# Gated cross-attention layers, self-attention and a top-two expert mixture per batch

A Trainium2 kernel in raw Bass, and a series of changes to it. Each change is traced through the code, then its result is given.

The kernel runs 32 batches through five software stages, so one body call works on batches `a` to `e` at once; five calls are peeled, a `Fori` loop follows, and four more calls drain the pipeline. SP issues DMAs, PE does matmuls and transposes into PSUM, ScalarE does exponentials and most of the high fp16 halves, VectorE does the low halves, maxima and normalisation, and GpSimd does memsets, biases and sums. Everything is ordered by hand with semaphores. A `Chain` holds one semaphore and a list of steps, and `after(step, b)` gives the count reached when that step of batch `b` has finished, one increment per step. The context arrives in `ctf`, is split into fp16 parts in `kvA`, is read there by the key and value projections, and is copied on to `kvB`.

## The inputs

The reference program's inputs, by name, type and shape:

~~~text
x: float32 [32, 112, 256]
ctx_768: float32 [32, 375, 192]
g_xattn: float32 [2]
g_ffn: float32 [2]
L0_xattn_Wq: float32 [256, 256]
L0_xattn_Wk: float32 [256, 192]
L0_xattn_Wv: float32 [256, 192]
L0_xattn_Wo: float32 [256, 256]
L0_xattn_bo: float32 [256]
L0_ffn_W: float32 [256, 256]
L0_ffn_b: float32 [256]
L0_ffn_lora_down: float32 [4, 100]
L0_ffn_lora_up: float32 [50, 4]
L0_ffn_down_aux: float32 [100, 256]
L0_ffn_up_aux: float32 [256, 50]
L1_xattn_Wq: float32 [256, 256]
L1_xattn_bq: float32 [256]
L1_xattn_Wk: float32 [192, 256]
L1_xattn_bk: float32 [256]
L1_xattn_Wv: float32 [192, 256]
L1_xattn_bv: float32 [256]
L1_ffn_W_qkv: float32 [256, 768]
L1_ffn_b_qkv: float32 [768]
L1_ffn_W_gate: float32 [256, 8]
L1_ffn_b_gate: float32 [8]
L1_ffn_W_experts: float32 [8, 256, 256]
L1_ffn_b_experts: float32 [8, 256]
~~~

## The kernel

This version passes the check below. Parts that the changes do not touch are left out, as marked.

~~~python
import math
from contextlib import ExitStack
import concourse.bass as bass
from concourse import mybir
F32 = mybir.dt.float32
F16 = mybir.dt.float16
U32 = mybir.dt.uint32
ALU = mybir.AluOpType
ACT = mybir.ActivationFunctionType
AX = mybir.AxisListType
P = 128
SX = 16.0
SW = 256.0
SM = 1024.0
STAGES = 5
SHIFT2 = math.log(16) * 4 * SX ** 2
EPS = 1e-5
DMA = 16
PEEL = 5
class Chain:
    def __init__(self, sem, steps, by=1):
        self.sem, self.steps, self.by = sem, steps.split(), by
    def after(self, step, b):
        return b * (self.by * len(self.steps)) + self.by * (self.steps.index(step) + 1)
def past(b):
    return not (isinstance(b, int) and b < 0)
def flamingo_kernel(nc, x, ctx_T, ctx_n, consts, consts16, k_init, gates, bias_rows, w_lin, lora_downT, down_aux, lora_upT, up_auxT,
                    w_l1v, w_l1qT, w_l1kT, b_l1q, w_qk, w_vg, b_stack, w_exp, b_exp, out):
    NB, LQ, D = x.shape
    _, LKP, NKC, DN = ctx_n.shape
    LK = LKP * NKC
    KD = D // P
    H0, HD0 = 4, D // 4
    H1, HD1 = 16, D // 16
    E = w_exp.shape[2]
    NG = 4
    with ExitStack() as ctx:
        def sb(name, shape, dt=F32):
            return ctx.enter_context(nc.sbuf_tensor(name, shape, dt))
        def pair(name, shape):
            return sb(name + "_hi", shape, F16), sb(name + "_lo", shape, F16)
        def chain(name, steps, by=1):
            return Chain(ctx.enter_context(nc.semaphore(name)), steps, by)
        def sem(name):
            return ctx.enter_context(nc.semaphore(name))
        quad = ctx.enter_context(nc.psum_tensor("quad", [P, 4, 512], F32))
        bankD, bankC, bankB, bankE = (ctx.enter_context(nc.psum_tensor(f"bank{n}", [P, 512], F32)) for n in "DCBE")
# ... lines 48 to 62 left out
        WQ, WK, WV, WO, WF = range(5)
# ... lines 64 to 68 left out
        RANK, UDIM = lora_upT.shape[0], up_auxT.shape[0]
# ... lines 70 to 74 left out
        NQK, NVG = 2 * D, D + E
        wqk, wvg = sb("wqk", [P, KD, NQK]), sb("wvg", [P, KD, NVG])
        wqk_hi, wqk_lo = pair("wqks", [P, KD, NQK])
        wvg_hi, wvg_lo = pair("wvgs", [P, KD, NVG])
        NST = DN + NQK + NVG
        stack_f = sb("stack_f", [2, NST])
        stack_h = sb("stack_h", [2, NST], F16)
        stack = sb("stack", [P, NST], F16)
        b_A = stack[:, 0:DN]
        b_qk = stack[:, DN:DN + NQK]
        b_vg = stack[:, DN + NQK:NST]
        wex = sb("wex", [P, KD, E, D])
        wex_hi, wex_lo = pair("wexs", [P, KD, E, D])
        bex = sb("bex", [P, D])
        bex16 = sb("bex16", [P, D], F16)
        ctf = sb("ctf", [P, KD, LK])
        kvA, kvB = sb("kvA", [P, 3, LK], F16), sb("kvB", [P, 3, LK], F16)
        kc0 = sb("kc0", [P, 2, LK], F16)
        kcA, kcB, kcm = (sb(n, [P, LK], F16) for n in ("kcA", "kcB", "kcm"))
        ctn = sb("ctn", [LKP, NKC, DN])
        k_hi, k_lo = pair("k", [P, KD, LK])
        v0 = sb("v0", [LKP, NKC, H0, HD0 + 1])
        xin, xg = sb("xin", [LQ, D]), sb("xg", [LQ, D])
        x1, x1g = sb("x1", [LQ, D]), sb("x1g", [LQ, D])
        x2, x2g = sb("x2", [LQ, D]), sb("x2g", [LQ, D])
        x3, acc, xout = sb("x3", [LQ, D]), sb("acc", [LQ, D]), sb("xout", [LQ, D])
        ln_st = [sb(f"ln{n}_st", [LQ, 6]) for n in range(4)]
        ln_mv = [sb(f"ln{n}_mv", [LQ, 2]) for n in range(4)]
        ln_ve = [sb(f"ln{n}_ve", [LQ, 1]) for n in range(4)]
        ln_rs = [sb(f"ln{n}_rs", [LQ, 1]) for n in range(4)]
        xn = [sb(f"xn{n}", [LQ, D]) for n in range(4)]
        xT = [pair(f"xT{n}", [P, KD, LQ]) for n in range(4)]
        q_hi, q_lo = pair("q", [P, KD, LQ])
        mx0, m0h = sb("mx0", [LQ, P]), sb("m0h", [P, LQ], F16)
        p0T = sb("p0T", [LKP, 2, NKC, 2, LQ])
        rec0, o0 = sb("rec0", [LQ, H0]), sb("o0", [LQ, D])
        oT_hi, oT_lo = pair("oT", [P, KD, LQ])
        qp_hi, qp_lo = pair("qp", [P, KD, LQ])
        mx1, m1h = sb("mx1", [LQ, 1]), sb("m1h", [P, LQ], F16)
        p1T = sb("p1T", [LKP, NKC, LQ])
        z = sb("z", [P, KD, LQ])
# ... lines 116 to 121 left out
        pick0, pick1, comb = sb("pick0", [LQ, E]), sb("pick1", [LQ, E]), sb("comb", [LQ, E])
        rsg, cgS, cgb, cT = sb("rsg", [LQ, 1]), sb("cgS", [LQ, E]), sb("cgb", [LQ, P]), sb("cT", [P, LQ], F16)
        mx2, m2h = sb("mx2", [LQ, P]), sb("m2h", [P, LQ], F16)
        p2T = sb("p2T", [LQ, 4, 4, LQ])
        p2_hi, p2_lo = pair("p2", [LQ, 4, 4, P])
# ... lines 127 to 168 left out
        def at(i):
            return [i - s if 0 <= i - s < NB else None for s in range(STAGES)]
        def iterations(eng, body):
            for i in range(PEEL):
                body(*at(i))
            with eng.Fori(PEEL, NB) as i:
                body(i, i - 1, i - 2, i - 3, i - 4)
            for i in range(NB, NB + STAGES - 1):
                body(*at(i))
        @block.sync
        def _(sp):
# ... lines 180 to 185 left out
            def load_ctx_T(b):
                if past(b - 1):
                    sp.wait_ge(ctT[0].sem, ctT[0].after("lo", b - 1))
                    sp.wait_ge(ctT[1].sem, ctT[1].after("lo", b - 1))
                sp.dma_start(ctf[:], ctx_T[b]).then_inc(ct_in.sem, DMA)
            def load_ctx_n(c):
                if past(c - 1):
                    sp.wait_ge(zs.sem, zs.after("ps", c - 1))
                sp.dma_start(ctn[:], ctx_n[c]).then_inc(cn_in.sem, DMA)
            def load_x(b):
                if past(b - 1):
                    sp.wait_ge(xg_s.sem, xg_s.after("sum", b - 1))
                    sp.wait_ge(ln[0].sem, ln[0].after("xn", b - 1))
                sp.dma_start(xin[:], x[b]).then_inc(x_in.sem, DMA)
# ... lines 200 to 208 left out
            def copy_A_to_B(a):
                sp.wait_ge(ctT[0].sem, ctT[0].after("lo", a))
                sp.wait_ge(ctT[1].sem, ctT[1].after("lo", a))
                if past(a - 1):
                    sp.wait_ge(copyBC.sem, copyBC.after("m", a - 1))
                sp.dma_start(kvB[:], kvA[:]).then_inc(copyAB.sem, DMA)
            def store(d):
                sp.wait_ge(fin.sem, fin.after("sum", d))
                sp.dma_start(out[d], xout[:]).then_inc(stored.sem, DMA)
# ... lines 218 to 228 left out
            def body(a, b, c, d, e, more):
                A, B, C, DD, EE = (v is not None for v in (a, b, c, d, e))
                if A: load_x(a)
                if C: load_ctx_n(c)
                if A and more: load_ctx_T(a + 1)
                if B: copy_B_to_C(b)
                if A: copy_A_to_B(a)
                if EE: store(e)
# ... lines 237 to 245 left out
        def _(pe):
            mm = pe.matmul
            def group(o, terms):
                for n, (w, m) in enumerate(terms):
                    last = mm(o, w, m, start=(n == 0), stop=(n == len(terms) - 1))
                return last
            def three(wh, wl, mh, ml):
                return [(wh, mh), (wh, ml), (wl, mh)]
# ... lines 254 to 265 left out
            pe.wait_ge(prep, PREP)
            pe.wait_ge(prep_pool, POOL_PREP)
            pe.wait_ge(loads[0], 7 * DMA)
            def kv_terms(w, cols, keys, stationary_w):
                wh, wl = lin_hi[:, w, :, cols], lin_lo[:, w, :, cols]
                xh, xl, xs = kvA[:, 0, keys], kvA[:, 1, keys], kvA[:, 2, keys]
                terms = [(wh[:, 0], xh), (wh[:, 0], xl), (wl[:, 0], xh), (wh[:, 1], xs), (wl[:, 1], xs)]
                return terms if stationary_w else [(m, w) for w, m in terms]
            def project_k(a):
                pe.wait_ge(ctT[0].sem, ctT[0].after("lo", a))
                pe.wait_ge(ctT[1].sem, ctT[1].after("lo", a))
                if past(a - 1):
                    pe.wait_ge(st0[0].sem, st0[0].after("exp", a - 1))
# ... lines 279 to 281 left out
            def project_v(a):
                if past(a - 1):
                    pe.wait_ge(st0[1].sem, st0[1].after("exp", a - 1))
                for c in range(NKC):
                    last = group(quad[0:LKP, 2 + c // 2, c % 2 * D:(c % 2 + 1) * D],
                                 kv_terms(WV, slice(0, D), slice(c * LKP, (c + 1) * LKP), False))
                last.then_inc(vps.sem, 1)
            def norm_T(n, b, bank, free, step, fb):
                pe.wait_ge(ln[n].sem, ln[n].after("xn", b))
                if past(fb):
                    pe.wait_ge(free.sem, free.after(step, fb))
                for c in range(KD):
                    last = pe.transpose(bank[:, c * LQ:(c + 1) * LQ], xn[n][:, c * P:(c + 1) * P], ident[0:LQ, 0:LQ])
                last.then_inc(xTs[n].sem, 1)
# ... lines 296 to 303 left out
            def scores0(b):
                pe.wait_ge(qs.sem, qs.after("hi", b))
                pe.wait_ge(kps.sem, kps.after("lo", b))
                pe.wait_ge(vps.sem, vps.after("copy", b))
                if past(b - 3):
                    pe.wait_ge(st2[1].sem, st2[1].after("exp", b - 3))
# ... lines 310 to 314 left out
            def max0_T(b):
                pe.wait_ge(sh0[0].sem, sh0[0].after("max", b))
                pe.wait_ge(sh0[1].sem, sh0[1].after("max", b))
                pe.wait_ge(qs.sem, qs.after("lo", b))
                pe.transpose(bankB[:, 0:LQ], mx0[:], ident[0:LQ, 0:LQ]).then_inc(mt0.sem, 1)
# ... lines 320 to 332 left out
            def values0(b):
                pe.wait_ge(st0[0].sem, st0[0].after("exp", b))
                pe.wait_ge(st0[1].sem, st0[1].after("exp", b))
                for h in range(H0):
                    last = group(bankB[0:LQ, h * (HD0 + 1):(h + 1) * (HD0 + 1)],
                                 [(p0T[:, h % 2, c, h // 2, :], v0[:, c, h, :]) for c in range(NKC)])
                last.then_inc(pv0.sem, 1)
            def out0_T(b):
                pe.wait_ge(pv0.sem, pv0.after("norm", b))
                for c in range(KD):
                    last = pe.transpose(bankB[:, c * LQ:(c + 1) * LQ], o0[:, c * P:(c + 1) * P], ident[0:LQ, 0:LQ])
                last.then_inc(ot_s.sem, 1)
            def project_o(b):
                pe.wait_ge(ot_s.sem, ot_s.after("lo", b))
                group(bankB[0:LQ, 0:D], [t for c in range(KD) for t in three(
                    oT_hi[:, c, :], oT_lo[:, c, :], lin_hi[:, WO, c, :], lin_lo[:, WO, c, :])]).then_inc(wo_s.sem, 1)
            def ffn0(c_):
                pe.wait_ge(xTs[1].sem, xTs[1].after("lo", c_))
                h, l = xT[1]
                group(bankB[0:LQ, 0:D], [t for c in range(KD) for t in three(
                    h[:, c, :], l[:, c, :], lin_hi[:, WF, c, :], lin_lo[:, WF, c, :])]).then_inc(f0_s.sem, 1)
# ... lines 354 to 361 left out
            def scores1(c_):
                pe.wait_ge(qps.sem, qps.after("lo", c_))
                pe.wait_ge(copyBC.sem, copyBC.after("m", c_))
                group(bankC[0:LQ, 0:LK], [(qp_hi[:, 0, :], kc0[:, 0, :]), (qp_hi[:, 1, :], kcA[:])]).then_inc(sh1.sem, 1)
            def max1_T(c_):
                pe.wait_ge(sh1.sem, sh1.after("max", c_))
                pe.transpose(bankC[0:1, 0:LQ], mx1[:], ident[0:LQ, 0:LQ]).then_inc(mt1.sem, 1)
# ... lines 369 to 383 left out
            def out1(c_):
                pe.wait_ge(zs.sem, zs.after("copy", c_))
                group(bankC[0:LQ, 0:D + 1], [(z[:, c, :], wv1[:, c, :]) for c in range(KD)]).then_inc(o1_s.sem, 1)
# ... lines 387 to 401 left out
            def scores2(d, a, b):
                pe.wait_ge(qk_s.sem, qk_s.after("khi", d))
                if a is not None:
                    pe.wait_ge(kps.sem, kps.after("lo", a))
                    pe.wait_ge(vps.sem, vps.after("copy", a))
                elif b is not None:
                    pe.wait_ge(st0[0].sem, st0[0].after("exp", b))
# ... lines 409 to 417 left out
            def max2_T(d):
                pe.wait_ge(sh2.sem, sh2.after("max_b", d))
                pe.wait_ge(acc_s.sem, acc_s.after("sum", d))
                pe.transpose(bankD[:, 0:LQ], mx2[:], ident[0:LQ, 0:LQ]).then_inc(mt2.sem, 1)
# ... lines 422 to 455 left out
            def combine_T(d):
                pe.wait_ge(gate_s.sem, gate_s.after("bias", d))
                pe.wait_ge(qk_s.sem, qk_s.after("klo", d))
                pe.transpose(bankD[:, 0:LQ], cgb[:], ident[0:LQ, 0:LQ]).then_inc(cT_s.sem, 1)
            def expert_bias(d):
                pe.wait_ge(cT_s.sem, cT_s.after("copy", d))
                mm(bankD[0:LQ, 0:D], cT[:], bex16[:], start=True, stop=True).then_inc(cb_s.sem, 1)
            def body(a, b, c, d, e):
                A, B, C, DD, EE = (v is not None for v in (a, b, c, d, e))
                if EE: values2(e)
                if B: norm_T(0, b, bankB, f0_s, "x2", b - 1)
                if DD: norm_T(3, d, bankD, pv2, "norm", d - 1)
                if B: project_q(b)
                if DD: project_qk(d)
                if B: scores0(b)
                if DD: project_vg(d)
                if C: norm_T(2, c, bankC, o1_s, "x3", c - 1)
                if DD: experts(0, d)
                if B: max0_T(b)
                if C: query_keys(c)
                if B: scores0_T(0, b)
                if B: scores0_T(1, b)
                if C: scores1(c)
                if DD: experts(1, d)
                if A: project_k(a)
                if C: max1_T(c)
                if DD: combine_T(d)
                if DD: expert_bias(d)
                if A: project_v(a)
                if C: scores1_T(c)
                if B: values0(b)
                if C: sums1(c)
                if B: out0_T(b)
                if DD: scores2(d, a, b)
                if DD: experts(2, d)
                if DD: max2_T(d)
                if C: out1(c)
                if DD: scores2_T(d)
                if B: project_o(b)
                if B: norm_T(1, b, bankB, wo_s, "x1", b)
                if B: ffn0(b)
                if DD: experts(3, d)
            iterations(pe, body)
        @block.scalar
        def _(act):
            act.wait_ge(loads[0], 7 * DMA)
            act.activation(th[:], gate_in[:], ACT.Tanh).then_inc(prep_act, 1)
            def hi(ch, step, b, dst, src, scale, free, fstep, fb):
                act.wait_ge(ch.sem, ch.after(step, b))
                if past(fb):
                    act.wait_ge(free.sem, free.after(fstep, fb))
                act.activation(dst, src, ACT.Copy, scale=scale).then_inc(ch.sem, 1)
            def cols(bank, k, w, rows=P):
                return bank[0:rows, 0:k * w].rearrange("p (k w) -> p k w", k=k)
            def keys_hi(a):
                hi(kps, "ps", a, k_hi[:], quad[:, 0:2, 0:LK], 1 / SW, st0[1], "ps", a - 1)
            def values_copy(a):
                hi(vps, "ps", a, v0[:].rearrange("p c h e -> p (c h) e")[:, :, 0:HD0],
                   quad[0:LKP, 2:4, :].rearrange("p n (w e) -> p (n w) e", e=HD0)[:, 0:NKC * H0, :], 1 / (SX * SW), pv0, "ps",
                   a - 1)
            def max0_copy(b):
                hi(mt0, "ps", b, m0h[:], bankB[:, 0:LQ], 1 / SM, st0[1], "ps", b - 1)
            def exp0(g, b):
                act.wait_ge(st0[g].sem, st0[g].after("ps", b))
                if past(b - 1):
                    act.wait_ge(pv0.sem, pv0.after("ps", b - 1))
                cs = (slice(0, 2), slice(2, 3))[g]
                w = (4, 2)[g] * LQ
                act.activation(p0T[:, :, cs].rearrange("p r c j q -> p r (c j q)"), quad[0:LKP, 2 * g:2 * g + 2, 0:w],
                               ACT.Exp, scale=HD0 ** -0.5 / SX ** 2).then_inc(st0[g].sem, 1)
            def out0_hi(b):
                hi(ot_s, "ps", b, oT_hi[:], cols(bankB, KD, LQ), SX, wo_s, "ps", b - 1)
            def qp_first(c):
                act.wait_ge(qps.sem, qps.after("ps", c))
                if past(c - 1):
                    act.wait_ge(st1.sem, st1.after("ps", c - 1))
                act.activation(m1h[32:33, :], bankC[0:1, LQ:2 * LQ], ACT.Copy, scale=1 / SW).then_inc(qps.sem, 1)
            def max1_copy(c):
                hi(mt1, "ps", c, m1h[0:1, :], bankC[0:1, 0:LQ], 1 / SM, st1, "ps", c - 1)
            def exp1(c):
                act.wait_ge(st1.sem, st1.after("ps", c))
                if past(c - 1):
                    act.wait_ge(zs.sem, zs.after("ps", c - 1))
                act.activation(p1T[:], cols(bankC, NKC, LQ, LKP), ACT.Exp, scale=SX ** -2).then_inc(st1.sem, 1)
            def sums1_copy(c):
                hi(zs, "ps", c, z[:], cols(bankC, KD, LQ), 1.0, o1_s, "ps", c - 1)
            def qk_hi(d):
# ... lines 543 to 548 left out
                act.activation(k2_hi[:], bankD[:, 2 * LQ:4 * LQ].rearrange("p (k w) -> p k w", k=KD), ACT.Copy,
                               scale=1 / SW).then_inc(qk_s.sem, 1)
            def v2_copy(d):
                act.wait_ge(vg_s.sem, vg_s.after("ps", d))
                if past(d - 1):
                    act.wait_ge(pv2.sem, pv2.after("ps", d - 1))
                act.activation(v2_hi[:, :, 0:HD1], bankE[0:LQ, 0:D].rearrange("p (h e) -> p h e", h=H1), ACT.Copy,
                               scale=1 / SW).then_inc(vg_s.sem, 1)
            def gate_exp(d):
                act.wait_ge(vg_s.sem, vg_s.after("negmax", d))
                if past(d - 1):
                    act.wait_ge(gate_s.sem, gate_s.after("recip", d - 1))
                act.activation(eg[:], bankE[0:LQ, D:D + E], ACT.Exp, bias=ng[:], scale=1 / (SX * SW), accum_out=sg[:])\
                    .then_inc(vg_s.sem, 1)
            def max2_copy(d):
                hi(mt2, "ps", d, m2h[:], bankD[:, 0:LQ], 1 / SM, st2[0], "ps", d - 1)
            def exp2(g, d):
# ... lines 566 to 568 left out
                ps = quad[0:LQ, 2 * g:2 * g + 2, 0:4 * LQ].rearrange("p n (i q) -> p n i q", i=4)
                act.activation(p2_hi[:, 2 * g:2 * g + 2, :, 0:LQ], ps, ACT.Exp, scale=HD1 ** -0.5 / SX ** 2)\
                    .then_inc(st2[g].sem, 1)
                act.activation(p2T[:, 2 * g:2 * g + 2].rearrange("p n i q -> p n (i q)"),
                               quad[0:LQ, 2 * g:2 * g + 2, 0:4 * LQ], ACT.Exp, scale=HD1 ** -0.5 / SX ** 2)\
                    .then_inc(st2[g].sem, 1)
            def weigh_experts(j, d):
                act.wait_ge(moe[j].sem, moe[j].after("ps", d))
                act.wait_ge(gate_s.sem, gate_s.after("scaled", d))
                for n in range(2):
                    e = 2 * j + n
                    if past(d - 1):
                        act.wait_ge(moe_sum[j].sem, moe_sum[j].after("odd", d - 1))
                    act.activation(part[:, e, :], bankE[0:LQ, n * D:(n + 1) * D], ACT.Identity, scale=cgS[:, e:e + 1])\
                        .then_inc(moe[j].sem, 1)
            def xT_hi(n, b, bank, free, fstep):
                hi(xTs[n], "ps", b, xT[n][0][:], cols(bank, KD, LQ), SX, free, fstep, b - 1)
            def body(a, b, c, d, e):
                A, B, C, DD, EE = (v is not None for v in (a, b, c, d, e))
                if B: xT_hi(0, b, bankB, qs, "ps")
                if DD: xT_hi(3, d, bankD, moe[NG - 1], "ps")
                if B: hi(qs, "ps", b, q_hi[:], cols(bankB, KD, LQ), 1 / SW, st0[1], "ps", b - 1)
                if DD: qk_hi(d)
                if DD: v2_copy(d)
                if C: xT_hi(2, c, bankC, qps, "ps")
                if DD: gate_exp(d)
                if B: max0_copy(b)
                if C: qp_first(c)
                if C: hi(qps, "first", c, qp_hi[:], cols(bankC, KD, LQ), 1 / SW, st1, "ps", c - 1)
                if DD: weigh_experts(0, d)
                if B: exp0(0, b)
                if B: exp0(1, b)
                if C: max1_copy(c)
                if DD: weigh_experts(1, d)
                if A: keys_hi(a)
                if C: exp1(c)
                if A: values_copy(a)
                if C: sums1_copy(c)
                if B: out0_hi(b)
                if DD: max2_copy(d)
                if DD: weigh_experts(2, d)
                if B: xT_hi(1, b, bankB, f0_s, "ps")
                if DD: exp2(0, d)
                if DD: exp2(1, d)
                if DD: weigh_experts(3, d)
            iterations(act, body)
        @block.vector
        def _(dve):
            ts, stt, tt = dve.tensor_scalar, dve.scalar_tensor_tensor, dve.tensor_tensor
            done = [0]
            def prepared(ins):
                ins.then_inc(prep, 1)
                done[0] += 1
                dve.wait_ge(prep, done[0])
            def split_w(dh, dl, src, scale=SW):
                prepared(ts(dh, src, scale, None, ALU.mult))
                prepared(stt(dl, src, scale, dh, ALU.mult, ALU.subtract))
            dve.wait_ge(prep_pe, 1)
            prepared(dve.tensor_copy(t1[:], quad[0:RANK, 0, 0:D]))
# ... lines 628 to 630 left out
            dve.wait_ge(prep_pe, 3)
            prepared(tt(lin[:, WF], lin[:, WF], quad[:, 2, 0:2 * D].rearrange("p (k n) -> p k n", k=KD), ALU.add))
            split_w(lin_hi[:], lin_lo[:], lin[:])
            dve.wait_ge(prep_pe, 4)
# ... lines 635 to 638 left out
            dve.wait_ge(loads[0], 7 * DMA)
            dve.wait_ge(prep_pool, POOL_PREP)
            prepared(ts(stack_f[:], stack_f[:], SW, None, ALU.mult))
            prepared(dve.tensor_copy(stack_h[:], stack_f[:]))
# ... lines 643 to 645 left out
            prepared(dve.tensor_copy(bex16[:], bex[:]))
            prepared(stt(bex16[64:64 + E, :], bex[64:64 + E, :], 1.0, bex16[64:64 + E, :], ALU.mult, ALU.subtract))
            dve.wait_ge(loads[5], DMA)
            split_w(wex_hi[:], wex_lo[:], wex[:])
            dve.wait_ge(prep_act, 1)
            for n, s in enumerate((1 / (SX * SW), 1 / (SX * SW), 1.0, 1 / (SX * SW), 1.0)):
                prepared(ts(gsc[:, n:n + 1], th[:, min(n, 3):min(n, 3) + 1], s, None, ALU.mult))
            for n in range(3):
                prepared(ts(gbrow[:, n, :], brow[:, n, :], th[:, n:n + 1], None, ALU.mult))
            assert done[0] == PREP, done[0]
            def cols(bank, k, w, rows=P):
                return bank[0:rows, 0:k * w].rearrange("p (k w) -> p k w", k=k)
            def lo(ch, b, dst, src, scale, dst_hi, free, fstep, fb):
                dve.wait_ge(ch.sem, ch.after("hi", b))
                if past(fb):
                    dve.wait_ge(free.sem, free.after(fstep, fb))
                stt(dst, src, scale, dst_hi, ALU.mult, ALU.subtract).then_inc(ch.sem, 1)
            def stats(n, src, ready, step, b):
                dve.wait_ge(ready.sem, ready.after(step, b))
                if past(b - 1):
                    dve.wait_ge(ln[n].sem, ln[n].after("mean_var", b - 1))
                dve.bn_stats(ln_st[n][:], src[:]).then_inc(ln[n].sem, 1)
            def mean_var(n, b):
                dve.wait_ge(ln[n].sem, ln[n].after("stats", b))
                dve.nop(nofuse=True)
                dve.bn_aggr(ln_mv[n][:], ln_st[n][:]).then_inc(ln[n].sem, 1)
            def normalise(n, src, b):
                dve.wait_ge(ln[n].sem, ln[n].after("rstd", b))
                if past(b - 1):
                    dve.wait_ge(xTs[n].sem, xTs[n].after("ps", b - 1))
                ts(xn[n][:], src[:], ln_mv[n][:, 0:1], ln_rs[n][:], ALU.subtract, ALU.mult).then_inc(ln[n].sem, 1)
            def ctxT_lo(n, a):
                r = (slice(0, P), slice(64, P))[n]
                dve.wait_ge(ct_in.sem, ct_in.after("c", a))
                if past(a - 1):
                    dve.wait_ge(copyAB.sem, copyAB.after("c", a - 1))
                lo(ctT[n], a, kvA[r, 1 + n, :], ctf[r, n, :], SX, kvA[r, 2 * n, :], vps, "ps", a - 1)
            def keys_lo(a):
                lo(kps, a, k_lo[:], quad[:, 0:2, 0:LK], 1 / SW, k_hi[:], st0[1], "ps", a - 1)
            def max0(g, b):
                dve.wait_ge(sh0[g].sem, sh0[g].after("ps", b))
                if past(b - 1):
                    dve.wait_ge(mt0.sem, mt0.after("ps", b - 1))
                dve.tensor_reduce(mx0[:].rearrange("p (r j) -> p r j", r=2)[:, :, g], quad[0:LQ, 2 * g:2 * g + 2, 0:LK],
                                  AX.X, ALU.max).then_inc(sh0[g].sem, 1)
            def norm0(b):
                pv = bankB[0:LQ, 0:H0 * (HD0 + 1)].rearrange("p (h e) -> p h e", h=H0)
                dve.wait_ge(pv0.sem, pv0.after("ps", b))
                dve.reciprocal(rec0[:].rearrange("p (h o) -> p h o", o=1), pv[:, :, HD0:HD0 + 1]).then_inc(pv0.sem, 1)
                dve.wait_ge(pv0.sem, pv0.after("recip", b))
                if past(b - 1):
                    dve.wait_ge(ot_s.sem, ot_s.after("ps", b - 1))
                tt(o0[:].rearrange("p (h e) -> p h e", h=H0), pv[:, :, 0:HD0],
                   rec0[:].rearrange("p (h o) -> p h o", o=1).broadcast_to([LQ, H0, HD0]), ALU.mult).then_inc(pv0.sem, 1)
            def out0_lo(b):
                lo(ot_s, b, oT_lo[:], cols(bankB, KD, LQ), SX, oT_hi[:], wo_s, "ps", b - 1)
            def residual(ch, step, b, dst, bank, gate, base, base_s, frees):
                dve.wait_ge(ch.sem, ch.after("gated" if ch is o1_s else "ps", b))
                dve.wait_ge(base_s.sem, base_s.after("sum", b))
                for f, fs in frees:
                    if past(b - 1):
                        dve.wait_ge(f.sem, f.after(fs, b - 1))
                stt(dst[:], bank[0:LQ, 0:D], gate, base[:], ALU.mult, ALU.add).then_inc(ch.sem, 1)
            def max1(c):
                dve.wait_ge(sh1.sem, sh1.after("ps", c))
                if past(c - 1):
                    dve.wait_ge(mt1.sem, mt1.after("ps", c - 1))
                dve.tensor_reduce(mx1[:], bankC[0:LQ, 0:LK], AX.X, ALU.max).then_inc(sh1.sem, 1)
            def recip1(c):
                dve.wait_ge(o1_s.sem, o1_s.after("ps", c))
                dve.reciprocal(rr1[:], bankC[0:LQ, D:D + 1]).then_inc(o1_s.sem, 1)
                dve.wait_ge(o1_s.sem, o1_s.after("recip", c))
                ts(gr1[:], rr1[:], gsc[:, 2:3], None, ALU.mult).then_inc(o1_s.sem, 1)
            def qk_lo(d):
                dve.wait_ge(qk_s.sem, qk_s.after("khi", d))
# ... lines 721 to 728 left out
            def v2_lower(d):
                dve.wait_ge(vg_s.sem, vg_s.after("v", d))
                if past(d - 1):
                    dve.wait_ge(pv2.sem, pv2.after("ps", d - 1))
                stt(v2_lo[:, :, 0:HD1], bankE[0:LQ, 0:D].rearrange("p (h e) -> p h e", h=H1), 1 / SW, v2_hi[:, :, 0:HD1],
                    ALU.mult, ALU.subtract).then_inc(vg_s.sem, 1)
            def probs2_lo(g, d):
                dve.wait_ge(st2[g].sem, st2[g].after("exp", d))
# ... lines 737 to 741 left out
            def gate_negmax(d):
# ... lines 743 to 747 left out
                if past(d - 1):
                    dve.wait_ge(vg_s.sem, vg_s.after("exp", d - 1))
                ts(ng[:], mg[:], -1 / (SX * SW), None, ALU.mult).then_inc(vg_s.sem, 1)
            def gate_max(d):
                dve.wait_ge(vg_s.sem, vg_s.after("exp", d))
                if past(d - 1):
                    dve.wait_ge(gate_s.sem, gate_s.after("pick1", d - 1))
                dve.nop(nofuse=True)
                dve.max(top[:], eg[:]).then_inc(gate_s.sem, 1)
            def gate_index(d):
                dve.wait_ge(gate_s.sem, gate_s.after("top", d))
                dve.nop(nofuse=True)
                dve.max_index(topi[:], top[:], eg[:]).then_inc(gate_s.sem, 1)
            def gate_indexf(d):
                dve.wait_ge(gate_s.sem, gate_s.after("index", d))
                dve.tensor_copy(topf[:], topi[:, 0:2]).then_inc(gate_s.sem, 1)
            def gate_pick(d):
                dve.wait_ge(gate_s.sem, gate_s.after("indexf", d))
                if past(d - 1):
                    dve.wait_ge(gate_s.sem, gate_s.after("comb", d - 1))
                ts(pick0[:], iota, topf[:, 0:1], top[:, 0:1], ALU.is_equal, ALU.mult).then_inc(gate_s.sem, 1)
                ts(pick1[:], iota, topf[:, 1:2], top[:, 1:2], ALU.is_equal, ALU.mult).then_inc(gate_s.sem, 1)
            def gate_combine(d):
                dve.wait_ge(gate_s.sem, gate_s.after("pick1", d))
                if past(d - 1):
                    dve.wait_ge(gate_s.sem, gate_s.after("scaled", d - 1))
                tt(comb[:], pick0[:], pick1[:], ALU.add).then_inc(gate_s.sem, 1)
                dve.reciprocal(rsg[:], sg[:]).then_inc(gate_s.sem, 1)
            def gate_weights(d):
                dve.wait_ge(gate_s.sem, gate_s.after("recip", d))
                if past(d - 1):
                    dve.wait_ge(cT_s.sem, cT_s.after("ps", d - 1))
                ts(cgb[:].rearrange("p (t w) -> p t w", w=32)[:, 0:3, 0:E],
                   comb[:].rearrange("p (t e) -> p t e", t=1).broadcast_to([LQ, 3, E]), rsg[:], gsc[:, 4:5], ALU.mult, ALU.mult).then_inc(gate_s.sem, 1)
            def gate_scaled(d):
                dve.wait_ge(gate_s.sem, gate_s.after("bias", d))
                if past(d - 1):
                    dve.wait_ge(moe[NG - 1].sem, moe[NG - 1].after("odd", d - 1))
                ts(cgS[:], cgb[:, 0:E], 1 / (SX * SW), None, ALU.mult).then_inc(gate_s.sem, 1)
            def max2(d):
                dve.wait_ge(sh2.sem, sh2.after("ps", d))
# ... lines 789 to 794 left out
            def norm2(d):
# ... lines 796 to 798 left out
                dve.wait_ge(pv2.sem, pv2.after("recip", d))
                ts(rec2[:], rec2[:], gsc[:, 4:5], None, ALU.mult).then_inc(pv2.sem, 1)
                dve.wait_ge(pv2.sem, pv2.after("gated", d))
                if past(d - 1):
# ... lines 803 to 806 left out
            def combine_copy(d):
# ... lines 808 to 811 left out
                dve.wait_ge(cT_s.sem, cT_s.after("hi", d))
                stt(cT[32:32 + E, :], bankD[32:32 + E, 0:LQ], 1.0, cT[32:32 + E, :], ALU.mult, ALU.subtract).then_inc(cT_s.sem, 1)
            def start_sum(d):
                dve.wait_ge(cb_s.sem, cb_s.after("ps", d))
                dve.wait_ge(o1_s.sem, o1_s.after("x3", d))
                if past(d - 1):
                    dve.wait_ge(fin.sem, fin.after("sum", d - 1))
                tt(acc[:], bankD[0:LQ, 0:D], x3[:], ALU.add).then_inc(acc_s.sem, 1)
            def xT_lo(n, b, bank, free, fstep):
                lo(xTs[n], b, xT[n][1][:], cols(bank, KD, LQ), SX, xT[n][0][:], free, fstep, b - 1)
            def body(a, b, c, d, e):
                A, B, C, DD, EE = (v is not None for v in (a, b, c, d, e))
                if EE: norm2(e)
                if DD: normalise(3, x3, d)
                if B: normalise(0, xin, b)
                if C: normalise(2, x2, c)
                if B: xT_lo(0, b, bankB, qs, "ps")
                if DD: xT_lo(3, d, bankD, moe[NG - 1], "ps")
                if B: lo(qs, b, q_lo[:], cols(bankB, KD, LQ), 1 / SW, q_hi[:], st0[1], "ps", b - 1)
                if B: max0(0, b)
                if B: max0(1, b)
                if DD: qk_lo(d)
                if DD: v2_lower(d)
                if DD: gate_negmax(d)
                if A: ctxT_lo(0, a)
                if A: ctxT_lo(1, a)
                if C: xT_lo(2, c, bankC, qps, "ps")
                if DD: gate_max(d)
                if DD: gate_index(d)
                if DD: gate_indexf(d)
                if A: stats(0, xin, x_in, "x", a)
                if DD: gate_pick(d)
                if C: lo(qps, c, qp_lo[:], cols(bankC, KD, LQ), 1 / SW, qp_hi[:], st1, "ps", c - 1)
                if DD: gate_combine(d)
                if DD: gate_weights(d)
                if DD: gate_scaled(d)
                if C: max1(c)
                if DD: combine_copy(d)
                if DD: start_sum(d)
                if A: mean_var(0, a)
                if A: keys_lo(a)
                if B: norm0(b)
                if B: out0_lo(b)
                if DD: max2(d)
                if C: recip1(c)
                if C: residual(o1_s, "x3", c, x3, bankC, gr1[:, 0:1], x2g, x2g_s, [(ln[3], "xn"), (acc_s, "sum")])
                if C: stats(3, x3, o1_s, "x3", c)
                if C: mean_var(3, c)
                if B: residual(wo_s, "x1", b, x1, bankB, gsc[:, 0:1], xg, xg_s, [(ln[1], "xn"), (x1g_s, "sum")])
                if B: stats(1, x1, wo_s, "x1", b)
                if B: mean_var(1, b)
                if B: normalise(1, x1, b)
                if B: xT_lo(1, b, bankB, f0_s, "ps")
                if B: residual(f0_s, "x2", b, x2, bankB, gsc[:, 1:2], x1g, x1g_s, [(ln[2], "xn"), (x2g_s, "sum")])
                if B: stats(2, x2, f0_s, "x2", b)
                if B: mean_var(2, b)
                if DD: probs2_lo(0, d)
                if DD: probs2_lo(1, d)
            iterations(dve, body)
        @block.gpsimd
        def _(pool):
            pool.memset(stack[:], 0.0).then_inc(prep_pool, 1)
            pool.memset(mx0[:], 0.0).then_inc(prep_pool, 1)
            pool.memset(mx2[:], 0.0).then_inc(prep_pool, 1)
            pool.memset(m1h[:], 0.0).then_inc(prep_pool, 1)
            pool.memset(cgb[:], 0.0).then_inc(prep_pool, 1)
            pool.memset(v0[:, :, :, HD0:HD0 + 1], 1.0).then_inc(prep_pool, 1)
            pool.memset(v2_hi[:, :, HD1:HD1 + 1], SX).then_inc(prep_pool, 1)
            pool.memset(v2_lo[:, :, HD1:HD1 + 1], 0.0).then_inc(prep_pool, 1)
            pool.memset(p2_hi[:], 0.0).then_inc(prep_pool, 1)
            pool.memset(p2_lo[:], 0.0).then_inc(prep_pool, 1)
            pool.wait_ge(prep_pool, 3)
            pool.memset(mx2[:].rearrange("p (n w) -> p n w", n=4)[:, :, 4:5], -SHIFT2).then_inc(prep_pool, 1)
            pool.wait_ge(prep, PREP)
            def rstd(n, b):
                pool.wait_ge(ln[n].sem, ln[n].after("mean_var", b))
                pool.nop(nofuse=True)
                pool.tensor_scalar(ln_ve[n][:], ln_mv[n][:, 1:2], EPS, None, ALU.add).then_inc(ln[n].sem, 1)
                pool.wait_ge(ln[n].sem, ln[n].after("var_eps", b))
                pool.tensor_tensor(ln_rs[n][:], ln_ve[n][:], minus_half, ALU.pow).then_inc(ln[n].sem, 1)
            def add_bias(dst, src, n, ch, b, ready, step, free, fstep):
                pool.wait_ge(ready.sem, ready.after(step, b))
                if past(b - 1):
                    pool.wait_ge(free.sem, free.after(fstep, b - 1))
                pool.tensor_tensor(dst[:], src[:], gbrow[:, n, :], ALU.add).then_inc(ch.sem, 1)
            def ctxT_hi(n, a):
                pool.wait_ge(ct_in.sem, ct_in.after("c", a))
                if past(a - 1):
                    pool.wait_ge(copyAB.sem, copyAB.after("c", a - 1))
                    pool.wait_ge(vps.sem, vps.after("ps", a - 1))
                pool.nop(nofuse=True)
                pool.tensor_scalar(kvA[:, 2 * n, :], ctf[:, n, :], SX, 0.0, ALU.mult, ALU.add).then_inc(ctT[n].sem, 1)
            def add_experts(j, d):
                before = acc_s if j == 0 else moe_sum[j - 1]
                pool.wait_ge(before.sem, before.after("sum" if j == 0 else "odd", d))
                for n, step in enumerate(("even", "odd")):
                    if n:
                        pool.wait_ge(moe_sum[j].sem, moe_sum[j].after("even", d))
                    pool.wait_ge(moe[j].sem, moe[j].after(step, d))
                    pool.tensor_tensor(acc[:], part[:, 2 * j + n, :], acc[:], ALU.add).then_inc(moe_sum[j].sem, 1)
            def finish(d):
                pool.wait_ge(pv2.sem, pv2.after("norm", d))
                pool.wait_ge(moe_sum[NG - 1].sem, moe_sum[NG - 1].after("odd", d))
                if past(d - 1):
                    pool.wait_ge(stored.sem, stored.after("c", d - 1))
                pool.tensor_tensor(xout[:], o2[:], acc[:], ALU.add).then_inc(fin.sem, 1)
            def body(a, b, c, d, e):
                A, B, C, DD, EE = (v is not None for v in (a, b, c, d, e))
                if EE: finish(e)
                if B: add_bias(xg, xin, 0, xg_s, b, x_in, "x", wo_s, "x1")
                if C: add_bias(x2g, x2, 2, x2g_s, c, f0_s, "x2", o1_s, "x3")
                if A: ctxT_hi(0, a)
                if A: ctxT_hi(1, a)
                if A: rstd(0, a)
                if DD: add_experts(0, d)
                if DD: add_experts(1, d)
                if DD: add_experts(2, d)
                if C: rstd(3, c)
                if B: rstd(1, b)
                if B: add_bias(x1g, x1, 1, x1g_s, b, wo_s, "x1", f0_s, "x2")
                if B: rstd(2, b)
                if DD: add_experts(3, d)
            iterations(pool, body)
PREP = 29
POOL_PREP = 11
_OUT = ((32, 112, 256), "float32")
def kernel(x, ctx_768, g_xattn, g_ffn, L0_xattn_Wq, L0_xattn_Wk, L0_xattn_Wv, L0_xattn_Wo, L0_xattn_bo, L0_ffn_W,
           L0_ffn_b, L0_ffn_lora_down, L0_ffn_lora_up, L0_ffn_down_aux, L0_ffn_up_aux, L1_xattn_Wq, L1_xattn_bq,
           L1_xattn_Wk, L1_xattn_bk, L1_xattn_Wv, L1_xattn_bv, L1_ffn_W_qkv, L1_ffn_b_qkv, L1_ffn_W_gate,
           L1_ffn_b_gate, L1_ffn_W_experts, L1_ffn_b_experts):
    import numpy as np
    import concourse.bacc as bacc
    from concourse.bass_utils import run_bass_kernel_spmd
    f = lambda a: np.ascontiguousarray(np.asarray(a))
    B, LQ, D = x.shape
    LK, DK = ctx_768.shape[1:]
    T = 128
    def rows(w):
        return w.reshape(-1, T, w.shape[1]).transpose(1, 0, 2)
    def dup(w):
        return rows(np.concatenate([w[:DK], w[T:DK]], axis=0))
    ctx = np.asarray(ctx_768)
    ctx_T = np.concatenate([ctx, ctx[:, :, T:DK]], axis=2).transpose(0, 2, 1).reshape(B, 2, T, LK).transpose(0, 2, 1, 3)
    ctx_n = np.zeros((B, LK, 2 * T), np.float32)
    ctx_n[:, :, :DK] = ctx
    ctx_n[:, :, DK] = 1.0
    ctx_n = ctx_n.reshape(B, 3, LK // 3, 2 * T).transpose(0, 2, 1, 3)
    E = L1_ffn_W_gate.shape[1]
    consts = np.zeros((T, T + 4 + E), np.float32)
# ... lines 961 to 966 left out
    LKP = LK // 3
# ... lines 968 to 1013 left out
    args = {n: nc.dram_tensor("in_" + n, v.shape, mybir.dt.from_np(v.dtype), kind="ExternalInput").ap()
            for n, v in arrays.items()}
    out = nc.dram_tensor("out_x", _OUT[0], F32, kind="ExternalOutput").ap()
# ... lines 1017 to 1020 left out
~~~

## The check

Each version is built for the chip and then run in the instruction-level simulator with its race detector on. The run must end, and the outputs must be finite and agree with the reference within bounds. A version can fail by a data race (a PSUM bank conflict among them), a semaphore race, a deadlock, NaN or inf, wrong values, a read of memory that it has not written, or a refusal by the build. The simulator fills memory that was never written with NaN and refuses most reads of bytes that still belong to an earlier tile.

## Change 1, to the kernel above

~~~diff
--- before.py
+++ after.py
@@ -89,6 +89,7 @@
         bex16 = sb("bex16", [P, D], F16)
         ctf = sb("ctf", [P, KD, LK])
         kvA, kvB = sb("kvA", [P, 3, LK], F16), sb("kvB", [P, 3, LK], F16)
+        kvs = sb("kvs", [P, LK], F16)
         kc0 = sb("kc0", [P, 2, LK], F16)
         kcA, kcB, kcm = (sb(n, [P, LK], F16) for n in ("kcA", "kcB", "kcm"))
         ctn = sb("ctn", [LKP, NKC, DN])
@@ -500,6 +501,7 @@
         def _(act):
             act.wait_ge(loads[0], 7 * DMA)
             act.activation(th[:], gate_in[:], ACT.Tanh).then_inc(prep_act, 1)
+            act.wait_ge(prep_pool, POOL_PREP)
             def hi(ch, step, b, dst, src, scale, free, fstep, fb):
                 act.wait_ge(ch.sem, ch.after(step, b))
                 if past(fb):
@@ -507,6 +509,11 @@
                 act.activation(dst, src, ACT.Copy, scale=scale).then_inc(ch.sem, 1)
             def cols(bank, k, w, rows=P):
                 return bank[0:rows, 0:k * w].rearrange("p (k w) -> p k w", k=k)
+            def ctxT_hi(a):
+                act.wait_ge(ct_in.sem, ct_in.after("c", a))
+                if past(a - 1):
+                    act.wait_ge(ctT[1].sem, ctT[1].after("lo", a - 1))
+                act.activation(kvs[64:P, :], ctf[64:P, 1, :], ACT.Copy, scale=SX).then_inc(ctT[1].sem, 1)
             def keys_hi(a):
                 hi(kps, "ps", a, k_hi[:], quad[:, 0:2, 0:LK], 1 / SW, st0[1], "ps", a - 1)
             def values_copy(a):
@@ -585,6 +592,7 @@
                 hi(xTs[n], "ps", b, xT[n][0][:], cols(bank, KD, LQ), SX, free, fstep, b - 1)
             def body(a, b, c, d, e):
                 A, B, C, DD, EE = (v is not None for v in (a, b, c, d, e))
+                if A: ctxT_hi(a)
                 if B: xT_hi(0, b, bankB, qs, "ps")
                 if DD: xT_hi(3, d, bankD, moe[NG - 1], "ps")
                 if B: hi(qs, "ps", b, q_hi[:], cols(bankB, KD, LQ), 1 / SW, st0[1], "ps", b - 1)
@@ -675,11 +683,10 @@
                     dve.wait_ge(xTs[n].sem, xTs[n].after("ps", b - 1))
                 ts(xn[n][:], src[:], ln_mv[n][:, 0:1], ln_rs[n][:], ALU.subtract, ALU.mult).then_inc(ln[n].sem, 1)
             def ctxT_lo(n, a):
-                r = (slice(0, P), slice(64, P))[n]
                 dve.wait_ge(ct_in.sem, ct_in.after("c", a))
                 if past(a - 1):
                     dve.wait_ge(copyAB.sem, copyAB.after("c", a - 1))
-                lo(ctT[n], a, kvA[r, 1 + n, :], ctf[r, n, :], SX, kvA[r, 2 * n, :], vps, "ps", a - 1)
+                lo(ctT[n], a, kvA[:, 1 + n, :], ctf[:, n, :], SX, (kvA[:, 0, :], kvs[:])[n], vps, "ps", a - 1)
             def keys_lo(a):
                 lo(kps, a, k_lo[:], quad[:, 0:2, 0:LK], 1 / SW, k_hi[:], st0[1], "ps", a - 1)
             def max0(g, b):
@@ -872,6 +879,7 @@
         def _(pool):
             pool.memset(stack[:], 0.0).then_inc(prep_pool, 1)
             pool.memset(mx0[:], 0.0).then_inc(prep_pool, 1)
+            pool.memset(kvs[:], 0.0).then_inc(prep_pool, 1)
             pool.memset(mx2[:], 0.0).then_inc(prep_pool, 1)
             pool.memset(m1h[:], 0.0).then_inc(prep_pool, 1)
             pool.memset(cgb[:], 0.0).then_inc(prep_pool, 1)
@@ -880,7 +888,7 @@
             pool.memset(v2_lo[:, :, HD1:HD1 + 1], 0.0).then_inc(prep_pool, 1)
             pool.memset(p2_hi[:], 0.0).then_inc(prep_pool, 1)
             pool.memset(p2_lo[:], 0.0).then_inc(prep_pool, 1)
-            pool.wait_ge(prep_pool, 3)
+            pool.wait_ge(prep_pool, 4)
             pool.memset(mx2[:].rearrange("p (n w) -> p n w", n=4)[:, :, 4:5], -SHIFT2).then_inc(prep_pool, 1)
             pool.wait_ge(prep, PREP)
             def rstd(n, b):
@@ -894,13 +902,13 @@
                 if past(b - 1):
                     pool.wait_ge(free.sem, free.after(fstep, b - 1))
                 pool.tensor_tensor(dst[:], src[:], gbrow[:, n, :], ALU.add).then_inc(ch.sem, 1)
-            def ctxT_hi(n, a):
+            def ctxT_hi(a):
                 pool.wait_ge(ct_in.sem, ct_in.after("c", a))
                 if past(a - 1):
                     pool.wait_ge(copyAB.sem, copyAB.after("c", a - 1))
                     pool.wait_ge(vps.sem, vps.after("ps", a - 1))
                 pool.nop(nofuse=True)
-                pool.tensor_scalar(kvA[:, 2 * n, :], ctf[:, n, :], SX, 0.0, ALU.mult, ALU.add).then_inc(ctT[n].sem, 1)
+                pool.tensor_scalar(kvA[:, 0, :], ctf[:, 0, :], SX, 0.0, ALU.mult, ALU.add).then_inc(ctT[0].sem, 1)
             def add_experts(j, d):
                 before = acc_s if j == 0 else moe_sum[j - 1]
                 pool.wait_ge(before.sem, before.after("sum" if j == 0 else "odd", d))
@@ -920,8 +928,7 @@
                 if EE: finish(e)
                 if B: add_bias(xg, xin, 0, xg_s, b, x_in, "x", wo_s, "x1")
                 if C: add_bias(x2g, x2, 2, x2g_s, c, f0_s, "x2", o1_s, "x3")
-                if A: ctxT_hi(0, a)
-                if A: ctxT_hi(1, a)
+                if A: ctxT_hi(a)
                 if A: rstd(0, a)
                 if DD: add_experts(0, d)
                 if DD: add_experts(1, d)
@@ -933,7 +940,7 @@
                 if DD: add_experts(3, d)
             iterations(pool, body)
 PREP = 29
-POOL_PREP = 11
+POOL_PREP = 12
 _OUT = ((32, 112, 256), "float32")
 def kernel(x, ctx_768, g_xattn, g_ffn, L0_xattn_Wq, L0_xattn_Wk, L0_xattn_Wv, L0_xattn_Wo, L0_xattn_bo, L0_ffn_W,
            L0_ffn_b, L0_ffn_lora_down, L0_ffn_lora_up, L0_ffn_down_aux, L0_ffn_up_aux, L1_xattn_Wq, L1_xattn_bq,
~~~

The scaled fp16 copy of the second context chunk moves from GpSimd, which wrote `kvA[:, 2, :]`, to ScalarE, which writes rows 64 to 127 of a zeroed `kvs` that VectorE subtracts over all rows. Two things are to be checked: whether VectorE's waits in `ctxT_lo` cover every earlier reader of `kvA[:, 2, :]`, and whether the memset of `kvs` is ordered before its use on both engines.

The readers of `kvA[:, 2, :]` for batch `a - 1` are PE's `project_k` and `project_v` and the DMA of `copy_A_to_B`. VectorE, now its only writer, waits for `copyAB.after("c", a - 1)` and, inside `lo`, for `vps.after("ps", a - 1)`, which the last matmul of `project_v` raises. PE's body calls `project_k` before `project_v`, and the Trainium skill's PSUM page says that matmuls complete in program order, so both waits together cover every reader. With rows 0 to 63 of `kvs` zero, VectorE writes the rounded product there and the remainder in rows 64 to 127.

GpSimd's memsets up to its inner wait raise `prep_pool` by 11, `kvs` being the third, and the second memset of `mx2` makes 12. `POOL_PREP = 12`, and both ScalarE and VectorE wait for it before their bodies. The inner wait for 4 still covers the first `mx2` memset, now the fourth. In the loop ScalarE rewrites `kvs` only after `ctT[1].after("lo", a - 1)`, raised by VectorE's read, and VectorE reads after "hi".

Verdict: it passes the check.

Result: the version passed the check.

## Change 2, on top of change 1

This one passes the check and is taken as given; a later change starts from it.

~~~diff
--- before.py
+++ after.py
@@ -683,6 +683,7 @@
                     dve.wait_ge(xTs[n].sem, xTs[n].after("ps", b - 1))
                 ts(xn[n][:], src[:], ln_mv[n][:, 0:1], ln_rs[n][:], ALU.subtract, ALU.mult).then_inc(ln[n].sem, 1)
             def ctxT_lo(n, a):
+                r = (slice(0, P), slice(64, P))[n]
                 dve.wait_ge(ct_in.sem, ct_in.after("c", a))
                 if past(a - 1):
                     dve.wait_ge(copyAB.sem, copyAB.after("c", a - 1))
~~~

## Change 3, on top of change 1

~~~diff
--- before.py
+++ after.py
@@ -501,7 +501,6 @@
         def _(act):
             act.wait_ge(loads[0], 7 * DMA)
             act.activation(th[:], gate_in[:], ACT.Tanh).then_inc(prep_act, 1)
-            act.wait_ge(prep_pool, POOL_PREP)
             def hi(ch, step, b, dst, src, scale, free, fstep, fb):
                 act.wait_ge(ch.sem, ch.after(step, b))
                 if past(fb):
@@ -602,6 +601,7 @@
                 if DD: gate_exp(d)
                 if B: max0_copy(b)
                 if C: qp_first(c)
+                if A: ctxT_hi(a)
                 if C: hi(qps, "first", c, qp_hi[:], cols(bankC, KD, LQ), 1 / SW, st1, "ps", c - 1)
                 if DD: weigh_experts(0, d)
                 if B: exp0(0, b)
~~~

The change removes ScalarE's wait on `prep_pool` and adds a call of `ctxT_hi(a)` after `qp_first(c)`, beside the one that opens the body. Two things are to be checked: whether GpSimd's memset of `kvs` is ordered before ScalarE's first write of `kvs[64:P, :]`, and whether the increments of `ctT[1]` per batch match the steps that `Chain.after` counts.

GpSimd's `pool.memset(kvs[:], 0.0)` covers all 128 rows and signals its end on `prep_pool`. ScalarE writes rows 64 to 127 in `ctxT_hi(a)`, the first call of its body. In front of that write stand `act.wait_ge(loads[0], 7 * DMA)`, the Tanh, and the wait on `ct_in`, raised by the DMA into `ctf`; at batch 0 `past(a - 1)` is false, so the wait on `ctT[1]` drops out. Those waits count DMA completions, and VectorE's own `dve.wait_ge(prep_pool, POOL_PREP)` holds VectorE alone. The memset and the activation are two unordered writes of the same bytes, a data race. A memset that lands second leaves zeros in rows 64 to 127, so VectorE subtracts nothing there.

On `ctT[1]`, ScalarE now adds two increments per batch and VectorE one, against the two steps "hi" and "lo". The count is wrong, and the second activation is unordered against the first. That fault needs the second call, so the clash between the memset and the first call is met before it.

Verdict: it fails with a data race.

Result: the version failed with a data race.

~~~text
RaceCondition: Single-core race (core 0)
WRITE(kvs) without proper synchronization with prior op WRITE(kvs) which is Pool instruction #7, but this WRITE is only synchronized with Pool instructions through #4.
Prior Instruction I-4572 :  PL Memset out=[dt.float16@kvs_set:[[375, 128], [1, 375]]] mode=Const constant=0  update:S[prep_pool]++1
Current Instruction I-2718 : ACT Activation wait:S[ct_in]>=16 out=[dt.float16@kvs_set+24000:[[375, 64], [1, 375]]] in=[dt.float32@ctf_set+48375:[[750, 64], [1, 375]], 0, 16, 0] func=ActivationFunctionType.Copy  update:S[ctT1]++1
~~~

## Change 4, on top of change 2

~~~diff
--- before.py
+++ after.py
@@ -687,7 +687,7 @@
                 dve.wait_ge(ct_in.sem, ct_in.after("c", a))
                 if past(a - 1):
                     dve.wait_ge(copyAB.sem, copyAB.after("c", a - 1))
-                lo(ctT[n], a, kvA[:, 1 + n, :], ctf[:, n, :], SX, (kvA[:, 0, :], kvs[:])[n], vps, "ps", a - 1)
+                lo(ctT[n], a, kvA[r, 1 + n, :], ctf[r, n, :], SX, kvA[r, 2 * n, :], vps, "ps", a - 1)
             def keys_lo(a):
                 lo(kps, a, k_lo[:], quad[:, 0:2, 0:LK], 1 / SW, k_hi[:], st0[1], "ps", a - 1)
             def max0(g, b):
@@ -903,13 +903,13 @@
                 if past(b - 1):
                     pool.wait_ge(free.sem, free.after(fstep, b - 1))
                 pool.tensor_tensor(dst[:], src[:], gbrow[:, n, :], ALU.add).then_inc(ch.sem, 1)
-            def ctxT_hi(a):
+            def ctxT_hi(n, a):
                 pool.wait_ge(ct_in.sem, ct_in.after("c", a))
                 if past(a - 1):
                     pool.wait_ge(copyAB.sem, copyAB.after("c", a - 1))
                     pool.wait_ge(vps.sem, vps.after("ps", a - 1))
                 pool.nop(nofuse=True)
-                pool.tensor_scalar(kvA[:, 0, :], ctf[:, 0, :], SX, 0.0, ALU.mult, ALU.add).then_inc(ctT[0].sem, 1)
+                pool.tensor_scalar(kvA[:, 2 * n, :], ctf[:, n, :], SX, 0.0, ALU.mult, ALU.add).then_inc(ctT[n].sem, 1)
             def add_experts(j, d):
                 before = acc_s if j == 0 else moe_sum[j - 1]
                 pool.wait_ge(before.sem, before.after("sum" if j == 0 else "odd", d))
@@ -929,7 +929,8 @@
                 if EE: finish(e)
                 if B: add_bias(xg, xin, 0, xg_s, b, x_in, "x", wo_s, "x1")
                 if C: add_bias(x2g, x2, 2, x2g_s, c, f0_s, "x2", o1_s, "x3")
-                if A: ctxT_hi(a)
+                if A: ctxT_hi(0, a)
+                if A: ctxT_hi(1, a)
                 if A: rstd(0, a)
                 if DD: add_experts(0, d)
                 if DD: add_experts(1, d)
@@ -941,7 +942,7 @@
                 if DD: add_experts(3, d)
             iterations(pool, body)
 PREP = 29
-POOL_PREP = 12
+POOL_PREP = 11
 _OUT = ((32, 112, 256), "float32")
 def kernel(x, ctx_768, g_xattn, g_ffn, L0_xattn_Wq, L0_xattn_Wk, L0_xattn_Wv, L0_xattn_Wo, L0_xattn_bo, L0_ffn_W,
            L0_ffn_b, L0_ffn_lora_down, L0_ffn_lora_up, L0_ffn_down_aux, L0_ffn_up_aux, L1_xattn_Wq, L1_xattn_bq,
~~~

GpSimd's `ctxT_hi` again writes both chunks into `kvA`, VectorE's `lo` reads them there by `r`, and `POOL_PREP` becomes 11, while ScalarE's `ctxT_hi` stays. Two things are to be checked: whether `ctT[1]` receives per batch exactly the increments that `Chain.after` counts, and whether a wait for `POOL_PREP` on `prep_pool` covers every preparatory memset, the last one of `mx2` included.

For batch 0 `Chain.after` puts "hi" of `ctT[1]` at 1 and "lo" at 2. GpSimd's `ctxT_hi(1, a)` now raises `ctT[1]` after writing `kvA[:, 2, :]`. ScalarE's `ctxT_hi(a)` still writes `kvs` and raises `ctT[1]` too, and VectorE's `lo` adds a third. At batch 0 each of the two calls itself waits only for `ct_in`, and no semaphore orders one against the other, so either may come first.

VectorE's wait for 1 in `lo` is therefore met by ScalarE or by GpSimd, a semaphore race. If ScalarE arrives first, VectorE can read `kvA[r, 2 * n, :]`, rows 64 to 127 of `kvA[:, 2, :]`, before GpSimd has written them, and GpSimd can then overwrite VectorE's result. A chip could be harmed in the same way.

`prep_pool` still receives 12 increments, because the memset of `kvs` stays, while `POOL_PREP = 11`. A wait for 11 can pass with the last memset of `mx2` outstanding. This count is one too low, but `max2_T(d)` first reads `mx2` in the fourth body call, whereas the ambiguous wait stands in the first.

Verdict: it fails with a semaphore race.

Result: the version failed with a semaphore race.

~~~text
SemaphoreRace: DVE (I-3437) waits for semaphore $117 ctT1 >= 1, which can be met by Activation (I-2719) (incremented it to 1) and also by Pool (I-4573) (incremented it to 2): on hardware the wait may pass after either.
~~~

## Change 5, to the kernel above

~~~diff
--- before.py
+++ after.py
@@ -900,7 +900,7 @@
                     pool.wait_ge(copyAB.sem, copyAB.after("c", a - 1))
                     pool.wait_ge(vps.sem, vps.after("ps", a - 1))
                 pool.nop(nofuse=True)
-                pool.tensor_scalar(kvA[:, 2 * n, :], ctf[:, n, :], SX, 0.0, ALU.mult, ALU.add).then_inc(ctT[n].sem, 1)
+                pool.tensor_scalar(kvA[:, 0, :], ctf[:, 0, :], SX, 0.0, ALU.mult, ALU.add).then_inc(ctT[0].sem, 1)
             def add_experts(j, d):
                 before = acc_s if j == 0 else moe_sum[j - 1]
                 pool.wait_ge(before.sem, before.after("sum" if j == 0 else "odd", d))
~~~

GpSimd's `ctxT_hi(n, a)` now names chunk 0 of `kvA` and `ctf` and the semaphore `ctT[0]` for both values of `n`. Two things are to be checked: whether `ctT[0]` and `ctT[1]` each reach the "hi" and "lo" counts that their waiters expect, and whether all rows of `kvA[:, 2, :]` are written before `project_k`, `project_v` and `copy_A_to_B` read them.

Per batch GpSimd calls `ctxT_hi(0, a)` and `ctxT_hi(1, a)`. Both now raise `ctT[0]`, and VectorE's `lo` adds a third increment, against the two steps "hi" and "lo". `ctT[1]` gets nothing from GpSimd, so VectorE's wait for its "hi" count of 1 can never be met, nor the "lo" count of 2 that `project_k` and `copy_A_to_B` need. That alone would leave the engines waiting forever.

GpSimd's writes of `kvA[:, 2, :]` are gone as well: VectorE's slice reaches only rows 64 to 127, so rows 0 to 63 of `kvA[:, 2, :]` have no writer. The second call writes `kvA[:, 0, :]`, the bytes of the first. At batch 0 its wait on `ct_in` is already met, and the Trainium skill's GPSIMD page says that completion of one Pool instruction does not hold back the next. The two writes are unordered, a data race, and it is met first because the second write is free to issue, while a deadlock exists only once no engine can advance. Each core repeats equal values on its own partitions, so this pair would not harm a chip.

Verdict: it fails with a data race.

Result: the version failed with a data race.

~~~text
RaceCondition: Single-core race (core 0)
WRITE(kvA) without proper synchronization with prior op WRITE(kvA) which is Pool instruction #17, but this WRITE is only synchronized with Pool instructions through #15.
Prior Instruction I-4545 :  PL TensorScalarPtr out=[dt.float16@kvA_set:[[1125, 128], [1, 375]]] in=[dt.float32@ctf_set:[[750, 128], [1, 375]], 16, 0] op0=AluOpType.mult reverse0=False op1=AluOpType.add reverse1=False apply_transpose=False is_tensor_scalar_addr=False is_scalar_tensor_tensor=False is_tensor_tensor_scan=False negate_second_output=False  update:S[ctT0]++1
[cut]
~~~
